# A change to a kernel

A Trainium2 kernel in raw Bass. Each change is traced through the code before it is run; then its result is given, and at the end why.

## The inputs

From the reference program:

~~~python
kernel_name = 'mk_prb_d1_jaxref_r2_206248'
_drawn_inputs = setup_inputs
def setup_inputs(seed: int=0):
    np.random.seed(seed)
    _w = jnp.asarray
    def _L0_attn_setup():
        import jax, jax.numpy as jnp
        import numpy as np
        B, L, E, H = (4, 2048, 512, 16)
        D = E // H
        EPS = 0.0001
        key = jax.random.key(seed)
        k1, k2, k3 = jax.random.split(key, 3)
        x = jax.random.normal(k1, (B, L, E), dtype=jnp.float32)
        W_qkv = jax.random.normal(k2, (E, 3 * E), dtype=jnp.float32) * (1.0 / np.sqrt(E))
        b_qkv = jnp.zeros((3 * E,), dtype=jnp.float32)
        W_out = jax.random.normal(k3, (E, E), dtype=jnp.float32) * (1.0 / np.sqrt(E))
        b_out = jnp.zeros((E,), dtype=jnp.float32)
        return {'x': x, 'W_qkv': W_qkv, 'b_qkv': b_qkv, 'W_out': W_out, 'b_out': b_out}
    _L0_attn_in = _L0_attn_setup()
    def _L0_ffn_setup():
        import jax, jax.numpy as jnp
        import numpy as np
        N_EXPERT_CAPACITY = 2
        key = jax.random.key(seed)
        k1, k2, k3, k4 = jax.random.split(key, 4)
        B, S, D, E, F = (8, 512, 512, 8, 1024)
        x = jax.random.normal(k1, (B, S, D), dtype=jnp.float32)
        choice_w = jax.random.uniform(k2, (E, D), dtype=jnp.float32, minval=-1.0, maxval=1.0) * (1.0 / np.sqrt(D))
        w1 = jax.random.uniform(k3, (E, D, F), dtype=jnp.float32, minval=-1.0, maxval=1.0) * (1.0 / np.sqrt(D))
        w2 = jax.random.uniform(k4, (E, F, D), dtype=jnp.float32, minval=-1.0, maxval=1.0) * (1.0 / np.sqrt(F))
        return {'x': x, 'choice_w': choice_w, 'w1': w1, 'w2': w2}
    _L0_ffn_in = _L0_ffn_setup()
    _d = {'L0_attn_x': _L0_attn_in['x'], 'L0_attn_W_qkv': _L0_attn_in['W_qkv'], 'L0_attn_b_qkv': _L0_attn_in['b_qkv'], 'L0_attn_W_out': _L0_attn_in['W_out'], 'L0_attn_b_out': _L0_attn_in['b_out'], 'L0_ffn_choice_w': _L0_ffn_in['choice_w'], 'L0_ffn_w1': _L0_ffn_in['w1'], 'L0_ffn_w2': _L0_ffn_in['w2']}
    _x0 = _d['L0_attn_x']
    _d['L0_attn_x'] = jax.random.normal(jax.random.fold_in(jax.random.key(seed), 1), (2, 4096, 512), dtype=_x0.dtype)
    del _x0
    return _d
def setup_inputs(seed=0):
    import zlib
    import numpy as np
    out = dict(_drawn_inputs(seed))
    spreads = {'L0_attn_b_qkv': (0.0, 0.1), 'L0_attn_b_out': (0.0, 0.1)}
    factors = {}
    for name, (base, spread) in spreads.items():
        noise = np.random.default_rng([zlib.crc32(name.encode()), seed]).standard_normal(out[name].shape)
        drawn = base * np.exp(spread * noise) if base else spread * noise
        out[name] = jnp.asarray(drawn.astype(out[name].dtype))
    for name, factor in factors.items():
        out[name] = (out[name] * factor).astype(out[name].dtype)
    return out
~~~

## The kernel

This version passes the check below. Parts that the changes do not touch are left out, as marked.

~~~python
from contextlib import ExitStack
import numpy as np
import concourse.bass as bass
from concourse import mybir
ALU = mybir.AluOpType
ACT = mybir.ActivationFunctionType
AX = mybir.AxisListType
F32 = mybir.dt.float32
F32R = mybir.dt.float32r
BF16 = mybir.dt.bfloat16
I32 = mybir.dt.int32
P = 128
B, L, D = 2, 4096, 512
H, HD = 16, 32
E, F = 8, 1024
CAP = L * 2 // E
KD = D // P
G = KD
HPG = P // HD
KF = F // P
BLK = 512
TPB = BLK // P
NBLK = L // BLK
NT = L // P
ROW = D + E
LN_EPS = 1e-5
NORM_EPS = 1e-4
UNITS = B * CAP // BLK
HALVES = CAP // BLK
# ... lines 30 to 36 stand in the diff
XN_TILES = B * NBLK * TPB
RES = 2
BASE = BLK
ROUTE = BITS + 4
C_IDENT, C_BLOCK, C_LOWER, C_IOTA, C_COS, C_SIN, C_EIGHT, C_TILE, C_PCOL, C_HEAD, C_END = np.cumsum(
    [0, P, P, P, P, NT, NT, 8, NT, 1, HPG]).tolist()
def constants():
# ... lines 44 to 57 left out
    bits = np.zeros((P, 2 * NT), np.int32)
# ... lines 59 to 61 left out
class Steps:
    def __init__(self, eng, sem):
        self.eng, self.sem, self.base, self.n, self.outer = eng, sem, 0, 0, []
    def did(self, ins):
        ins.then_inc(self.sem, 1)
        self.n += 1
    def wait(self):
        self.eng.wait_ge(self.sem, self.base + self.n)
    def enter(self, turn, per_turn):
        self.outer.append((self.base, self.n, per_turn))
        self.base, self.n = self.base + self.n + turn * per_turn, 0
    def leave(self, turns):
        base, n, per_turn = self.outer.pop()
        assert self.n == per_turn, f"{self.n} steps in a body of {per_turn}"
        self.base, self.n = base, n + turns * per_turn
def build(nc, x, w_qkv, b_qkv, w_out, b_out, choice_w, w1, w2, consts, bits, out, scratch):
    xf = x.rearrange("b l d -> (b l) d")
    of = out.rearrange("b l d -> (b l) d")
# ... lines 80 to 82 left out
    pieces, eights = cells.rearrange("(n c) -> n c", c=P), cells.rearrange("(n c) -> n c", c=E)
    with ExitStack() as ctx:
        def sem(name):
            return ctx.enter_context(nc.semaphore(name))
        def keep(name, shape, dt=F32):
            return ctx.enter_context(nc.sbuf_tensor(name, shape, dt))
        ps = ctx.enter_context(nc.psum_tensor("ps", [P, 8, 512], F32))
        con = keep("con", [P, C_END])
        bit = keep("bit", [P, 2 * NT], I32)
# ... lines 92 to 101 left out
        which = keep("which", [P, 1])
# ... lines 103 to 106 left out
        ident = con[:, C_IDENT:C_BLOCK]
        same_block = con[:, C_BLOCK:C_LOWER]
        earlier = con[:, C_LOWER:C_IOTA]
        with ExitStack() as early:
            def sb(name, shape, dt=F32):
                return early.enter_context(nc.sbuf_tensor(name, shape, dt))
# ... lines 113 to 115 left out
            wo_hi = sb("wo_hi", [P, KD, D], F32R)
            wo_lo = sb("wo_lo", [P, KD, D], F32R)
# ... lines 118 to 120 left out
            bk = sb("bk", [P, D])
            bv = sb("bv", [P, D])
# ... lines 123 to 126 left out
            work = sb("work", [P, 2, G, 132])
            xo = sb("xo", [P, 2 + RES, D])
            bo = sb("bo", [P, D])
            bq = sb("bq", [P, KD])
            logit = sb("logit", [P, NT, E])
# ... lines 132 to 141 stand in the diff
            thr = sb("thr", [P, 2], I32)
            cand = sb("cand", [P, 2], I32)
# ... lines 144 to 146 left out
        probE = route[:, 0, :].rearrange("p (e t) -> p e t", e=E)
        probT, mark = (route[:, i, :].rearrange("p (h c) -> p h c", h=2) for i in (1, 2))
        xT_raw = route[:, 0:2, :].rearrange("p a (k c) -> p (a k) c", c=P)
        x_half = (xo[:, 2:4, :], xo[:, 0:2, :])
        by_pe = {0: 0, 1: 1, NBLK: 2, NBLK + 1: 3}
# ... lines 152 to 157 stand in the diff
            return qT[:, part, L // 2:].rearrange("p (k d) -> p k d", k=KD)
        def q_part(pair, par):
            return pair[:, 1, :, :, :].rearrange("p g t c -> p (g t c)")[:, par * D:(par + 1) * D].rearrange(
                "p (g c) -> p g c", g=G)
        with ExitStack() as late:
            def sb(name, shape, dt=F32):
                return late.enter_context(nc.sbuf_tensor(name, shape, dt))
# ... lines 165 to 173 left out
            rows = sb("rows", [P, TPB, KD, P])
# ... lines 175 to 182 left out
        with ExitStack() as between:
            def sb(name, shape, dt=F32):
                return between.enter_context(nc.sbuf_tensor(name, shape, dt))
            sb("below_lists", [P, 2 * KD * (3 * D + E) + G * L + 2 * KD * D + KD * BLK])
# ... lines 187 to 194 stand in the diff
        xn_stored = [sem(f"xn_stored{s}") for s in range(2)]
        dve_steps = sem("dve_steps")
        wo_ready, wo_hi_ready = sem("wo_ready"), sem("wo_hi_ready")
        w_ready, w_hi_ready = sem("w_ready"), sem("w_hi_ready")
        var_ready, std_ready = sem("var_ready"), sem("std_ready")
        tr_done, xT_hi_ready, xT_ready = sem("tr_done"), sem("xT_hi_ready"), sem("xT_ready")
        mm_done, lg_read = sem("mm_done"), sem("lg_read")
        k_read, v_read = sem("k_read"), sem("v_read")
        q_read = sem("q_read")
        k_hi_ready, k_ready, vv_ready = sem("k_hi_ready"), sem("k_ready"), sem("vv_ready")
        kv_zero, kv_done = sem("kv_zero"), sem("kv_done")
        sums_ready = sem("sums_ready")
        q_hi_ready, q_ready, ctx_done = sem("q_hi_ready"), sem("q_ready"), sem("ctx_done")
        sin_ready, o_raw, o_ready = sem("sin_ready"), sem("o_raw"), sem("o_ready")
        otr_done, oT_hi_ready, oT_ready = sem("otr_done"), sem("oT_hi_ready"), sem("oT_ready")
        out_done, fin = sem("out_done"), sem("fin")
        base_in, base_ready = [sem(f"base_in{s}") for s in range(2)], sem("base_ready")
        out_stored = [sem(f"out_stored{s}") for s in range(RES)]
        soft_sub, soft_exp, prob_ready, prob_stored = sem("soft_sub"), sem("soft_exp"), sem("prob_ready"), sem("prob_stored")
# ... lines 214 to 231 left out
        def _(sp):
# ... lines 233 to 236 left out
            def store_normed(j, s):
                sp.wait_ge(xn_ready, j * TPB + (2 * s + 2))
                sp.dma_start(normed[bass.ds(j * BLK + 2 * s * P, 2 * P), :].rearrange("(t p) d -> p t d", p=P),
                             x_half[s]).then_inc(xn_stored[s], 16)
# ... lines 241 to 243 left out
            def load_pieces(j, s):
                for i in range(HPG):
                    sp.dma_start(
                        xn[i * HD:(i + 1) * HD, 2 * s:2 * s + 2, :].rearrange("r t (a c) -> r (t a) c", c=P),
                        normed[bass.ds(j * BLK + 2 * s * P, 2 * P), i * P:(i + 1) * P].rearrange(
                            "(t r) c -> r t c", r=HD)).then_inc(pieces_in[s], 16)
            def load_weights(part):
                if part == O:
                    sp.dma_start(raw_weights(part), w_out.rearrange("(k p) d -> p k d", p=P)).then_inc(w_in[part], 16)
                    return
                for i in range(HPG):
                    sp.dma_start(raw_weights(part)[i * HD:(i + 1) * HD, :, :],
                                 w_qkv[i * P:(i + 1) * P, part * D:(part + 1) * D].rearrange("(k j) d -> j k d", j=HD)
# ... lines 257 to 280 stand in the diff
                                 w1[bass.ds(e, 1), i * P:(i + 1) * P, :].rearrange("e (k p) f -> p (e k) f", p=HD)
                                 ).then_inc(w1_in, 16)
            def load_w2(e):
                sp.dma_start(w2_raw[:, :, :], w2[bass.ds(e, 1), :, :].rearrange("e (k p) d -> p (e k) d", p=P)
                             ).then_inc(w2_in, 16)
            for b in range(B):
                def next_x(j, s):
                    sp.wait_ge(xn_stored[s], j * 16)
                    load_x(j, s)
                def next_pieces(j, s):
                    sp.wait_ge(xn_stored[s], (j + 1) * 16)
                    apart(sp)
                    sp.wait_ge(xT_ready, (j - 1) * TPB + 2 * s + 2)
# ... lines 294 to 323 left out
                if b == B - 1:
                    sp.wait_ge(mm_done, AHEAD + B * NBLK * 12)
                    load_w1(0)
                    sp.wait_ge(q_ready, B * NT)
                    load_w2(0)
            with sp.Fori(0, E) as e:
                nxt_e = (e + 1) % E
                sp.wait_ge(w1_ready, (e + 1) * KF)
                load_w1(nxt_e)
                sp.wait_ge(w2_ready, (e + 1) * KF)
                load_w2(nxt_e)
            sp.wait_ge(w1_in, HPG * 16 * (E + 1))
            sp.wait_ge(w2_in, 16 * (E + 1))
            for s in range(2):
                sp.wait_ge(xn_stored[s], 16 * B * NBLK)
            for s in range(RES):
                sp.wait_ge(out_stored[s], 16 * B * NT // RES)
            sp.wait_ge(prob_stored, DMA_AHEAD + 16 * B)
            for b in range(B):
                sp.wait_ge(added[b], 16 * E * SLOT_TILES)
# ... lines 344 to 357 stand in the diff
                    rows[:, tt, a, :], None, pieces[:, :],
                    bass.IndirectOffsetOnAxis(ap=idx_row[:, b, tile, a:a + 1], axis=0)).then_inc(rows_in[tt], 16)
            def gather_gain(unit, tt):
                col = unit * TPB + tt
                nc.gpsimd.indirect_dma_start(gain[:, unit % 2, tt, :], None, eights[:, :],
                                             bass.IndirectOffsetOnAxis(ap=idx_gain[:, col:col + 1], axis=0)
                                             ).then_inc(gain_in[unit % 2], 16)
# ... lines 365 to 450 left out
        def _(act):
            def sqrt(j, s):
                act.wait_ge(var_ready, j * 2 + s + 1)
                nc.scalar.activation(std[:, :], var1[:, :], ACT.Sqrt).then_inc(std_ready, 1)
            def turned_hi(j, t, matmuls, bank=7):
                act.wait_ge(tr_done, by_pe[j] * TPB + t + 1)
                if matmuls is not None:
                    act.wait_ge(mm_done, AHEAD + matmuls)
                nc.scalar.copy(xT_hi[:, :, t * P:(t + 1) * P],
                               ps[:, bank, :].rearrange("p (k c) -> p k c", k=KD)).then_inc(xT_hi_ready, 1)
# ... lines 461 to 470 left out
            def first_unit(t):
                if t == 10:
                    act.wait_ge(w1_in, HPG * 16)
# ... lines 474 to 479 left out
            def q_weights(m):
                sl = slice(m * P, (m + 1) * P)
                nc.scalar.copy(wq_hi[:, :, sl], raw_weights(Q)[:, :, sl]).then_inc(w_hi_ready, 1)
            act.wait_ge(w_in[Q], HPG * 16)
            q_weights(0)
            turned_hi(0, 0, None, 4)
            turned_hi(0, 1, None, 5)
            act.wait_ge(ch_turned, 1)
            nc.scalar.copy(wq_hi[:, :, 3 * D:3 * D + E], ch).then_inc(ch_hi_ready, 1)
            q_weights(1)
            turned_hi(0, 2, None, 6)
# ... lines 491 to 499 stand in the diff
                    act.wait_ge(mm_done, AHEAD + n * 12 + products)
                    nc.scalar.activation(qT[:, m, bass.ds(i * BLK, BLK)], ps[:, bank, :], ACT.Relu,
                                         bias=bq[:, m:m + 1]).then_inc(q_read, 1)
                def k_high(n, t):
                    act.wait_ge(k_read, AHEAD + n * TPB + t + 1)
                    act.wait_ge(kv_done, AHEAD + n * TPB + max(t - 1, 0))
                    nc.scalar.activation(k_hi[:, t % 2, :], kf, ACT.Relu).then_inc(k_hi_ready, 1)
                def block(i):
                    n = b * NBLK + i
                    sqrt(n + 1, 0)
                    q_out(n, i, 0, 5, 1)
                    q_out(n, i, 1, 6, 2)
                    q_out(n, i, 2, 5, 3)
# ... lines 513 to 533 stand in the diff
                q_out(n_last, NBLK - 1, 0, 5, 1)
                for t in range(TPB):
                    if b < B - 1 and t < 2:
                        sqrt(n_last + 1, t)
                    k_high(n_last, t)
# ... lines 539 to 546 left out
                def step(t, ring):
# ... lines 548 to 553 left out
                    if t < NT:
                        act.wait_ge(ctx_done, b * NT + t + 1)
                        act.wait_ge(o_raw, AHEAD + b * NT + t)
                        nc.scalar.activation(work[:, 0, :, :], ps[:, 0:4, 132:264], ACT.Copy,
                                             scale=con[:, bass.ds(C_SIN + t, 1)]).then_inc(sin_ready, 1)
# ... lines 559 to 567 left out
                    elif t == NT:
                        for tt in range(TPB):
                            turned_hi(n_last + 1, tt, None, tt)
                    if t == 2:
                        act.wait_ge(xn_stored[1], 16 * min((b + 1) * NBLK + 1, B * NBLK))
                    if t >= 2:
                        held, uses = (t - 2) % RES, b * (NT // RES) + (t - 2) // RES
                        act.wait_ge(out_done, AHEAD + b * NT + t - 1)
                        if uses > 0:
# ... lines 577 to 583 stand in the diff
                        act.wait_ge(up_done, n * KF + m + 1)
                        act.wait_ge(h_ready, AHEAD + n * KF + max(m - 1, 0))
                        nc.scalar.activation(hf[:, m % 2, :], ps[:, m % 2, :], ACT.Silu).then_inc(silu_done, 1)
# ... lines 587 to 597 left out
                    for tt in range(TPB):
# ... lines 599 to 605 left out
                        if u == UNITS - 1:
                            if tt == 0:
                                act.wait_ge(w1_in, (e + 2) * (HPG * 16))
# ... lines 609 to 611 left out
        def _(dve):
            me = Steps(dve, dve_steps)
            def norm_stats(j, s):
                src = x_half[s]
                dve.wait_ge(x_in[s], (j + 1) * 16)
                for tt in range(2):
                    me.did(nc.vector.bn_stats(stats[:, tt, :], src[:, tt, :]))
# ... lines 619 to 639 stand in the diff
                        dve.wait_ge(tr_done, turn * TPB - 2 + 2 * s)
# ... lines 641 to 654 stand in the diff
                nc.vector.transpose(
                    xT_raw.rearrange("p k (a r) -> p a k r", a=HPG),
                    xn[:, t, :].rearrange("p (a k j) -> p a k j", a=HPG, k=KD)).then_inc(pieces_turned, 1)
            def pieces_lo(j, t):
                dve.wait_ge(xT_hi_ready, j * TPB + t + 1)
                sl = slice(t * P, (t + 1) * P)
                nc.vector.tensor_tensor(xT_lo[:, :, sl], xT_raw, xT_hi[:, :, sl].bitcast(F32),
                                        ALU.subtract).then_inc(xT_ready, 1)
            def turned_lo(j, t, bank=7):
                dve.wait_ge(xT_hi_ready, j * TPB + t + 1)
                sl = slice(t * P, (t + 1) * P)
                nc.vector.tensor_tensor(xT_lo[:, :, sl], ps[:, bank, :].rearrange("p (k c) -> p k c", k=KD),
                                        xT_hi[:, :, sl].bitcast(F32), ALU.subtract).then_inc(xT_ready, 1)
# ... lines 668 to 687 left out
            def list_tail(b, turn, copies, bank=4):
# ... lines 689 to 693 left out
                nc.vector.tensor_tensor(idx_quad[:, :, :],
                                        idx_v[:, :].rearrange("p (a t) -> p a t", a=1).to_broadcast([P, HPG, 8]),
                                        con[:, C_HEAD:C_END].rearrange("p (a t) -> p a t", t=1).to_broadcast([P, HPG, 8]),
                                        ALU.mult).then_inc(idx_known, 1)
# ... lines 698 to 702 left out
            def list_rows(b, turn, bank=4):
                dve.wait_ge(idx_spread, turn + 1)
                nc.vector.tensor_scalar(idx_row[:, b, :, :].rearrange("p t a -> p a t"),
                                        ps[:, bank, 32:64].rearrange("p (a t) -> p a t", a=HPG), float(KD), which[:, :],
                                        ALU.mult, ALU.add).then_inc(idx_ready, 1)
            def w1_low(m, ready):
                dve.wait_ge(w1_hi_ready, ready)
                sl = slice(m * P, (m + 1) * P)
                nc.vector.tensor_tensor(w1_lo[:, :, sl], w1_raw[:, :, sl], w1_hi[:, :, sl].bitcast(F32),
# ... lines 712 to 718 stand in the diff
                                    ).then_inc(rows_turned, 1)
            def rows_lo(unit, tt):
                dve.wait_ge(xi_hi_ready, unit * TPB + tt + 1)
                sl = slice(tt * P, (tt + 1) * P)
                nc.vector.tensor_tensor(xi_lo[:, :, sl], rowsT[:, tt % 2, :, :],
                                        xi_hi[:, :, sl].bitcast(F32), ALU.subtract).then_inc(xi_ready, 1)
# ... lines 725 to 736 left out
            def first_unit(t):
                if t in (17, 21, 25, 29):
                    rows_turn(0, (t - 17) // 4)
                elif t in (19, 23, 27, 31):
# ... lines 741 to 748 stand in the diff
                nc.vector.tensor_tensor(wq_lo[:, :, sl], raw_weights(Q)[:, :, sl], wq_hi[:, :, sl].bitcast(F32),
                                        ALU.subtract).then_inc(w_ready, 1)
            q_weights(0)
            turned_lo(0, 0, 4)
            turned_lo(0, 1, 5)
            dve.wait_ge(ch_hi_ready, 1)
            nc.vector.tensor_tensor(wq_lo[:, :, 3 * D:3 * D + E], ch, wq_hi[:, :, 3 * D:3 * D + E].bitcast(F32),
                                    ALU.subtract)
            q_weights(1)
# ... lines 758 to 764 stand in the diff
                nc.vector.tensor_tensor(lo[:, :, :], raw_weights(part), hi[:, :, :].bitcast(F32), ALU.subtract
                                        ).then_inc(w_ready, 1)
            def small_tables():
                dve.wait_ge(table_in, 2 * 16)
                me.did(nc.vector.tensor_tensor(quad[:, :], con[:, C_HEAD:C_END], con[:, C_EIGHT:C_EIGHT + HPG], ALU.mult))
                me.wait()
                me.did(nc.vector.tensor_reduce(which[:, :], quad[:, :], AX.X, ALU.add))
                me.did(nc.vector.tensor_reduce(fold[:, 0, :], ident.rearrange("p (a r) -> p r a", a=HPG), AX.X, ALU.add))
                me.wait()
                for i in range(1, HPG):
# ... lines 775 to 781 stand in the diff
                me.wait()
                apart(dve)
                def v_out(n, tile, t, products):
                    par = t % 2
                    dve.wait_ge(mm_done, AHEAD + n * 12 + products)
                    nc.vector.tensor_tensor(vf[:, :, 0:P].rearrange("p (a g) c -> p a g c", a=2),
                                            ps[:, 5:7, 0:HALF].rearrange("p a (g c) -> p a g c", c=P),
                                            bv[:, :].rearrange("p (a g c) -> p a g c", a=2, c=P),
                                            ALU.add).then_inc(v_read, 1)
                    nc.vector.tensor_copy(logit[:, bass.ds(tile, 1), :].rearrange("p t e -> p (t e)"),
                                          ps[:, 6, HALF:HALF + E]).then_inc(lg_read, 1)
                    dve.wait_ge(v_read, AHEAD + n * TPB + t + 1)
                    v = vf[:, :, 0:VW]
                    for trig, c in ((0, C_COS), (1, C_SIN)):
                        me.did(nc.vector.tensor_scalar(vv_hi[:, par, :, trig, 0:VW], v,
                                                       con[:, bass.ds(c + tile, 1)], None, ALU.mult))
                    me.wait()
                    for trig, c in ((0, C_COS), (1, C_SIN)):
                        last = nc.vector.scalar_tensor_tensor(
                            vv_lo[:, par, :, trig, 0:VW], v, con[:, bass.ds(c + tile, 1)],
                            vv_hi[:, par, :, trig, 0:VW].bitcast(F32), ALU.mult, ALU.subtract)
                    last.then_inc(vv_ready, 1)
                def k_out(n, t, products):
                    dve.wait_ge(mm_done, AHEAD + n * 12 + products)
                    nc.vector.tensor_tensor(kf, ps[:, 4, :], bk[:, :], ALU.add).then_inc(k_read, 1)
                def k_low(n, t):
                    par = t % 2
# ... lines 809 to 825 stand in the diff
                    me.enter(turn, N_BLOCK)
                    n = b * NBLK + turn + 1
                    for s in range(2):
# ... lines 829 to 838 stand in the diff
                    norm_half(n_last + 1, 0, 2)
                for t in range(TPB):
                    v_out(n_last, (NBLK - 1) * TPB + t, t, 2 * t + 2)
                    k_out(n_last, t, 2 * t + 3)
                    k_low(n_last, t)
# ... lines 844 to 847 left out
                def softmax_start():
                    me.did(nc.vector.tensor_reduce(top[:, :], logit[:, :, :], AX.X, ALU.max))
                    me.wait()
                    nc.vector.tensor_tensor(logit[:, :, :], logit[:, :, :],
                                            top[:, :].rearrange("p (t e) -> p t e", e=1).to_broadcast([P, NT, E]),
                                            ALU.subtract).then_inc(soft_sub, 1)
# ... lines 854 to 887 left out
                def count(s):
# ... lines 889 to 891 left out
                    for h in range(2):
                        last = nc.vector.tensor_scalar(mark[:, h, :], probT[:, h, :], cand[:, h:h + 1].bitcast(F32),
# ... lines 894 to 904 left out
                def rank_marks():
                    for h in range(2):
# ... lines 907 to 909 left out
                        last = nc.vector.tensor_scalar(equal[:, h, :], probT[:, h, :], t_h, None, ALU.is_equal, ALU.add,
# ... lines 911 to 960 left out
                def step(t, ring):
# ... lines 962 to 977 left out
                    if t < NT:
# ... lines 979 to 982 left out
                        me.wait()
                        o4 = o[:, :, 0:P].rearrange("p g (h c) -> p g h c", h=HPG)
                        r4 = rden[:, :, :].rearrange("p g (h c) -> p g h c", c=1).to_broadcast([P, G, HPG, HD])
                        nc.vector.tensor_tensor(o4, o4, r4, ALU.mult).then_inc(o_ready, 1)
# ... lines 987 to 992 left out
                    if t == NT + 1 and b < B - 1:
                        for tt in range(TPB):
                            turned_lo(n_last + 1, tt, tt)
                    if b == B - 1:
                        first_marks(t)
                        first_unit(t)
                stage2_steps(step)
# ... lines 1000 to 1007 stand in the diff
                    of_e = e + 1 if of_b == 0 else e
                    for m in range(KF):
# ... lines 1010 to 1013 left out
                        me.wait()
                        nc.vector.tensor_tensor(h_lo[:, m, :], hf[:, m % 2, :], h_hi[:, m, :].bitcast(F32),
                                                ALU.subtract).then_inc(h_ready, 1)
                        if u == 0:
                            dve.wait_ge(w2_hi_ready, e * KF + m + 1)
                            nc.vector.tensor_tensor(w2_lo[:, m, :], w2_raw[:, m, :], w2_hi[:, m, :].bitcast(F32),
                                                    ALU.subtract).then_inc(w2_ready, 1)
# ... lines 1021 to 1028 left out
                    for tt in range(TPB):
# ... lines 1030 to 1032 left out
                        if made and tt == 1:
                            list_rows(of_b, turn)
# ... lines 1035 to 1041 stand in the diff
                (a_hi, a_lo), (b_hi, b_lo) = lhs, rhs
                nc.tensor.matmul(dst, a_hi, b_hi, start=start, stop=False, skip_group_check=True)
                nc.tensor.matmul(dst, a_hi, b_lo, start=False, stop=False, skip_group_check=True)
                return nc.tensor.matmul(dst, a_lo, b_hi, start=False, stop=stop, skip_group_check=True)
            def pair(ab, *where):
                return tuple(a[where] for a in ab)
            xT, wq, wo = (xT_hi, xT_lo), (wq_hi, wq_lo), (wo_hi, wo_lo)
            al = slice(None)
            def turn_x(j, t, bank=7):
                pe.wait_ge(xp_ready, by_pe[j] * TPB + (t + 1))
                if bank == 7 and j > 0:
                    pe.wait_ge(xT_ready, j * TPB + t)
                for k in range(KD):
                    last = nc.tensor.transpose(ps[:, bank, k * P:(k + 1) * P], xn[:, t, k * P:(k + 1) * P], ident)
                last.then_inc(tr_done, 1)
            def make_list(turn, c):
                if c == 0:
                    pe.wait_ge(fin, AHEAD + B * NT)
                    pe.wait_ge(idx_ready, AHEAD + turn)
                pe.wait_ge(list_dve, turn * 4 + (c + 1))
                for j in range(8):
                    last = nc.tensor.matmul(ps[:, 4, 16:32], one_lo[:, c % 2, j, :], pay[:, c * 8 + j, :],
                                            start=(c == 0 and j == 0), stop=(c == 3 and j == 7),
                                            skip_group_check=True)
                last.then_inc(list_pe, 1)
            def spread(turn, bank=4):
                pe.wait_ge(idx_known, turn + 1)
# ... lines 1069 to 1071 left out
            def first_list(t):
                if t == 8:
                    pe.wait_ge(list_dve, 4)
                    for j in range(NT):
                        last = nc.tensor.matmul(ps[:, 7, 16:32], first_lo[:, j // 8, j % 8, :], first_pay[:, j, :],
                                                start=j == 0, stop=j == NT - 1, skip_group_check=True)
# ... lines 1078 to 1090 stand in the diff
            for b in range(B):
                def q_half(m, bank, half):
                    cols = slice(half * HALF, (half + 1) * HALF)
                    for k in range(KD):
                        last = product(ps[:, bank, cols], pair(wq, al, k, slice(m * P, (m + 1) * P)),
                                       pair(xT, al, k, cols), k == 0, k == KD - 1)
                    if half == 1:
                        last.then_inc(mm_done, 1)
                def q_rest(m, bank):
                    for k in range(KD):
                        last = product(ps[:, bank, :], pair(wq, al, k, slice(m * P, (m + 1) * P)),
                                       pair(xT, al, k, al), k == 0, k == KD - 1)
                    last.then_inc(mm_done, 1)
                def v_of(t):
                    tok = slice(t * P, (t + 1) * P)
                    for bank, cols in ((5, slice(2 * D, 2 * D + HALF)), (6, slice(2 * D + HALF, 3 * D + E))):
                        for k in range(KD):
                            last = product(ps[:, bank, 0:cols.stop - cols.start], pair(xT, al, k, tok),
                                           pair(wq, al, k, cols), k == 0, k == KD - 1)
                    last.then_inc(mm_done, 1)
                def k_of(t):
                    tok = slice(t * P, (t + 1) * P)
                    for k in range(KD):
                        last = product(ps[:, 4, :], pair(xT, al, k, tok), pair(wq, al, k, slice(D, 2 * D)),
                                       k == 0, k == KD - 1)
                    last.then_inc(mm_done, 1)
                def kv(n, t):
# ... lines 1118 to 1120 left out
                    for g in range(G):
                        cols = slice(g * P, (g + 1) * P)
                        last = product(ps[:, g, 0:2 * VW].rearrange("p (a c) -> p a c", a=2),
# ... lines 1124 to 1132 left out
                def block(n, first):
# ... lines 1134 to 1146 left out
                    for t in range(TPB):
                        if t == 0:
                            if first:
                                pe.wait_ge(w_ready, KD + 1)
                            pe.wait_ge(q_read, AHEAD + n * KD + 3)
                        else:
# ... lines 1153 to 1160 stand in the diff
                            pe.wait_ge(q_read, AHEAD + n * KD + 4)
# ... lines 1162 to 1169 stand in the diff
                    pe.wait_ge(v_read, AHEAD + (n + 1) * TPB)
                    q_half(0, 5, 0)
                    kv(n, TPB - 1)
                block(b * NBLK, True)
                with pe.Fori(1, NBLK - 1) as i:
# ... lines 1175 to 1197 left out
                def step(t, ring):
                    par = ring % 2
                    if t < NT:
# ... lines 1201 to 1203 left out
                        for g in range(G):
                            last = product(ps[:, g, 0:264].rearrange("p (a c) -> p a c", a=2), (qh[:, g, :], ql[:, g, :]),
                                           (sum_hi[:, g, :, :], sum_lo[:, g, :, :]), True, True)
                        last.then_inc(ctx_done, 1)
                    if t == 0:
                        exchange(0)
                        for h in range(2):
                            last = nc.tensor.transpose(ps[:, 7, h * P:(h + 1) * P],
# ... lines 1212 to 1226 left out
                    if t >= 1 and not (t > NT):
# ... lines 1228 to 1233 left out
                        for g in range(G):
                            last = nc.tensor.transpose(ps[:, 6, g * P:(g + 1) * P], work[:, 1, g, 0:P], ident)
# ... lines 1236 to 1240 left out
                    if t >= 2:
# ... lines 1242 to 1246 left out
                        for k in range(KD):
                            last = product(ps[:, 5 - par, :], pair((k_hi, k_lo), al, par, slice(k * P, (k + 1) * P)),
                                           pair(wo, al, k, al), k == 0, k == KD - 1)
                        last.then_inc(out_done, 1)
# ... lines 1251 to 1254 left out
                    if t == NT + 1:
                        exchange(BITS + 3)
# ... lines 1257 to 1263 stand in the diff
                    pe.wait_ge(xT_ready, (n_last + 1) * TPB + TPB)
                    pe.wait_ge(fin, AHEAD + (b + 1) * NT - 1)
            xi, w1s, w2s, hs = (xi_hi, xi_lo), (w1_hi, w1_lo), (w2_hi, w2_lo), (h_hi, h_lo)
            with pe.Fori(0, E) as e:
                for u in range(UNITS):
                    n = e * UNITS + u
                    pe.wait_ge(xi_ready, (n + 1) * TPB)
                    for m in range(KF):
# ... lines 1272 to 1274 left out
                        for k in range(KD):
                            last = product(ps[:, m % 2, :], pair(w1s, al, k, slice(m * P, (m + 1) * P)),
                                           pair(xi, al, k, al), k == 0, k == KD - 1)
                        last.then_inc(up_done, 1)
                        if u % HALVES == 0 and m >= 4:
                            make_list(e * B + (u // HALVES + 1), m - 4)
                    for tt in range(TPB):
                        pe.wait_ge(y_ready, AHEAD + n * TPB + max(tt - 1, 0))
                        for k in range(KF):
# ... lines 1284 to 1287 left out
                            last = product(ps[:, 2 + tt % 2, :], pair(hs, al, k, slice(tt * P, (tt + 1) * P)),
# ... lines 1289 to 1294 left out
def kernel(**inputs):
# ... lines 1296 to 1299 left out
    table, bits = constants()
# ... lines 1301 to 1308 left out
~~~

## The check

Each version is built for the chip and then run in the instruction-level simulator with its race detector on. The run must end, and the outputs must be finite and agree with the reference within bounds. A version can fail by a data race, a semaphore race, a deadlock, NaN or inf, wrong values, a read of memory that it has not written, or a refusal by the build. The simulator fills memory that was never written with NaN and refuses most reads of bytes that still belong to an earlier tile. The race detector takes semaphore waits and drains, with what follows from them, as order. Queue order serves between TensorE's matmuls and transposes, except in the row-tile case below; on another engine it does not order a compute instruction's write after an earlier compute instruction's read, whatever the distance. It also counts as data races, when nothing orders them, two engines on one PSUM bank and 32-partition quadrant, reads included; two matmuls from different row tiles of one tiling mode into one bank and quadrant; and two Pool instructions in which different Q7 cores both read or both write the same 16 partitions, the cores being counted from each operand's start partition. A wait on an engine's compute instruction covers its earlier compute instructions. Most reads of SBUF or PSUM bytes last written under another tensor's name are refused, padding included.

## Change 1, to the kernel above

~~~diff
--- before.py
+++ after.py
@@ -30,7 +30,7 @@
 SLOT_TILES = CAP // P
 BITS = 30
 VW = P + 2
-CON_LOADS = 4
+CON_LOADS = 3
 HALF = D // 2
 Q, K, V, O = range(4)
 AHEAD, DMA_AHEAD = 1, 16
@@ -132,10 +132,10 @@
             prob = sb("prob", [P, NT, E])
             route = sb("route", [P, 3, 2 * P])
             stats = sb("stats", [P, 2, 6])
-            mv = sb("mv", [P, 2, 2])
+            mv = sb("mv", [P, 2, 2, 2])
             var1 = sb("var1", [P, 2])
             std = sb("std", [P, 2])
-            rstd = sb("rstd", [P, 2])
+            rstd = sb("rstd", [P, 2, 2])
             newt = sb("newt", [P, 2])
             rden = sb("rden", [P, G, HPG])
             top = sb("top", [P, NT])
@@ -152,6 +152,7 @@
         kf = work[:, 0, :, :].rearrange("p g c -> p (g c)")[:, 0:D]
         vf = work[:, 1, :, :]
         ch_rows = kf[0:E, :]
+        ch_perm = work[0:E, 1, :, :].rearrange("p g c -> p (g c)")[:, 0:D]
         ch = ps[:, 3, 512 - KD * E:].rearrange("p (k e) -> p k e", k=KD)
         sum_hi, sum_lo = vv_hi[:, 0, :, :, :], vv_lo[:, 0, :, :, :]
         def raw_weights(part):
@@ -187,8 +188,9 @@
             first_lo = sb("first_lo", [P, 4, 8, P], BF16)
             first_hi = sb("first_hi", [P, NT, 8], BF16)
             first_pay = sb("first_pay", [P, NT, 16], BF16)
-        table_in, con_in = sem("table_in"), sem("con_in")
+        ident_in, table_in, con_in, bo_in = sem("ident_in"), sem("table_in"), sem("con_in"), sem("bo_in")
         w_in = [sem(f"w{part}_in") for part in "qkvo"]
+        ch_perm_ready = sem("ch_perm_ready")
         ch_in, ch_turned, ch_hi_ready = sem("ch_in"), sem("ch_turned"), sem("ch_hi_ready")
         x_in, xn_ready = [sem(f"x_in{s}") for s in range(2)], sem("xn_ready")
         xp_ready, pieces_in, pieces_turned = sem("xp_ready"), [sem(f"pieces_in{s}") for s in range(2)], sem("pieces_turned")
@@ -257,24 +259,21 @@
                                  ).then_inc(w_in[part], 16)
             load_x(0, 0)
             load_x(0, 1)
-            sp.dma_start(con[:, :], consts).then_inc(table_in, 16)
-            sp.dma_start(bit[:, :], bits).then_inc(table_in, 16)
+            sp.dma_start(ident, consts[:, C_IDENT:C_BLOCK]).then_inc(ident_in, 16)
+            sp.dma_start(ch_rows, choice_w[:, :]).then_inc(ch_in, 16)
             load_weights(Q)
-            with nc.allow_non_contiguous_dma("router rows in the order of the pieces"):
-                for k in range(KD):
-                    sp.dma_start(ch_rows[:, k * P:(k + 1) * P].rearrange("e (i j) -> e i j", j=HD),
-                                 choice_w.rearrange("e (i k j) -> e k i j", i=HPG, k=KD)[:, k, :, :]
-                                 ).then_inc(ch_in, 16)
+            sp.dma_start(con[:, C_BLOCK:C_END], consts[:, C_BLOCK:C_END]).then_inc(table_in, 16)
             load_weights(V)
             with nc.allow_non_contiguous_dma("small transposed load"):
                 sp.dma_start(bq[:, :], b_qkv[0:D].rearrange("(m p) -> p m", p=P)).then_inc(con_in, 16)
-            for n, dst in ((1, bk), (2, bv)):
+            for n, dst in ((2, bv), (1, bk)):
                 sp.dma_start(dst[:, :], b_qkv[n * D:(n + 1) * D].rearrange("(a d) -> a d", a=1).to_broadcast([P, D])
                              ).then_inc(con_in, 16)
-            sp.dma_start(bo[:, :], b_out.rearrange("(a d) -> a d", a=1).to_broadcast([P, D])).then_inc(con_in, 16)
             load_weights(K)
             store_normed(0, 0)
             store_normed(0, 1)
+            sp.dma_start(bit[:, :], bits).then_inc(table_in, 16)
+            sp.dma_start(bo[:, :], b_out.rearrange("(a d) -> a d", a=1).to_broadcast([P, D])).then_inc(bo_in, 16)
             def load_w1(e):
                 for i in range(HPG):
                     sp.dma_start(w1_raw[i * HD:(i + 1) * HD, :, :],
@@ -344,14 +343,19 @@
         @block.gpsimd
         def _(pool):
             nc.gpsimd.memset(zero[:, :], 0.0)
-            pool.wait_ge(table_in, 2 * 16)
+            pool.wait_ge(ch_in, 16)
+            nc.gpsimd.tensor_copy(ch_perm.rearrange("e (k i j) -> e i k j", k=KD, i=HPG),
+                                  ch_rows.rearrange("e (i k j) -> e i k j", k=KD, i=HPG)).then_inc(ch_perm_ready, 1)
+            pool.wait_ge(table_in, 16)
             nc.gpsimd.tensor_copy(iota_bf[:, :], con[:, C_IOTA:C_COS]).then_inc(kv_zero, 1)
             pool.wait_ge(w_in[O], 16)
-            nc.gpsimd.tensor_copy(wo_hi[:, :, :], raw_weights(O)).then_inc(wo_hi_ready, 1)
-            pool.wait_ge(wo_hi_ready, 1)
-            nc.gpsimd.tensor_tensor(wo_lo[:, :, :], raw_weights(O), wo_hi[:, :, :].bitcast(F32), ALU.subtract
-                                    ).then_inc(wo_ready, 1)
-            pool.wait_ge(con_in, CON_LOADS * 16)
+            for k in range(KD):
+                nc.gpsimd.tensor_copy(wo_hi[:, k, :], raw_weights(O)[:, k, :]).then_inc(wo_hi_ready, 1)
+            for k in range(KD):
+                pool.wait_ge(wo_hi_ready, k + 1)
+                nc.gpsimd.tensor_tensor(wo_lo[:, k, :], raw_weights(O)[:, k, :], wo_hi[:, k, :].bitcast(F32), ALU.subtract
+                                        ).then_inc(wo_ready, 1)
+            pool.wait_ge(bo_in, 16)
             def gather_piece(unit, tt, a):
                 b, tile = unit // HALVES, unit % HALVES * TPB + tt
                 nc.gpsimd.indirect_dma_start(
@@ -491,9 +495,10 @@
             turned_hi(0, 3, None, 7)
             q_weights(2)
             q_weights(3)
-            for part in (V, K):
+            def kv_weights(part):
                 act.wait_ge(w_in[part], HPG * 16)
                 nc.scalar.copy(wq_hi[:, :, part * D:(part + 1) * D], raw_weights(part)).then_inc(w_hi_ready, 1)
+            kv_weights(V)
             act.wait_ge(con_in, CON_LOADS * 16)
             for b in range(B):
                 def q_out(n, i, m, bank, products):
@@ -513,21 +518,27 @@
                     sqrt(n + 1, 1)
                     q_out(n, i, 3, 4, 4)
                     for t in range(TPB):
+                        k_high(n, t)
                         pieces_hi(b * (NBLK - 2) + i - 1, t)
-                        k_high(n, t)
                 def first_block(n):
                     q_out(n, 0, 0, 5, 1)
                     q_out(n, 0, 1, 6, 2)
+                    if n == 0:
+                        kv_weights(K)
                     q_out(n, 0, 2, 5, 3)
                     q_out(n, 0, 3, 4, 4)
                     sqrt(n + 1, 0)
-                    for t in range(TPB):
-                        turned_hi(n + 1, t, n * 12 + (2 * t + 6))
-                        k_high(n, t)
-                        if t == 0:
-                            sqrt(n + 1, 1)
+                    k_high(n, 0)
+                    sqrt(n + 1, 1)
+                    k_high(n, 1)
+                    turned_hi(n + 1, 0, n * 12 + 6)
+                    k_high(n, 2)
+                    turned_hi(n + 1, 1, n * 12 + 8)
+                    turned_hi(n + 1, 2, n * 12 + 10)
+                    k_high(n, 3)
+                    turned_hi(n + 1, 3, n * 12 + 12)
                 first_block(b * NBLK)
-                act.wait_ge(wo_ready, 1)
+                act.wait_ge(wo_ready, KD)
                 with act.Fori(1, NBLK - 1) as i:
                     block(i)
                 n_last = (b + 1) * NBLK - 1
@@ -577,7 +588,7 @@
                             act.wait_ge(out_stored[held], uses * 16)
                         nc.scalar.copy(xo[:, held, :], ps[:, 5 - par, :]).then_inc(fin, 1)
                 stage2_steps(step)
-            with act.Fori(0, E) as e:
+            for e in range(E):
                 for u in range(UNITS):
                     n = e * UNITS + u
                     for m in range(KF):
@@ -619,21 +630,26 @@
                 me.wait()
                 apart(dve)
                 for tt in range(2):
-                    me.did(nc.vector.bn_aggr(mv[:, tt, :], stats[:, tt, :]))
-                me.wait()
-                nc.vector.tensor_scalar(var1[:, :], mv[:, :, 1], LN_EPS, None, ALU.add).then_inc(var_ready, 1)
-            def norm_rows(j, s, turn=None):
+                    me.did(nc.vector.bn_aggr(mv[:, s, tt, :], stats[:, tt, :]))
+                me.wait()
+                nc.vector.tensor_scalar(var1[:, :], mv[:, s, :, 1], LN_EPS, None, ALU.add).then_inc(var_ready, 1)
+            def norm_store(s):
+                src = x_half[s]
+                for tt in range(2):
+                    nc.vector.tensor_scalar(src[:, tt, :], src[:, tt, :], mv[:, s, tt, 0:1], rstd[:, s, tt:tt + 1],
+                                            ALU.subtract, ALU.mult).then_inc(xn_ready, 1)
+            def norm_rows(j, s, turn=None, store=True):
                 src = x_half[s]
                 dve.wait_ge(std_ready, j * 2 + s + 1)
-                me.did(nc.vector.reciprocal(rstd[:, :], std[:, :]))
-                me.wait()
-                me.did(nc.vector.tensor_tensor(newt[:, :], rstd[:, :], rstd[:, :], ALU.mult))
+                me.did(nc.vector.reciprocal(rstd[:, s, :], std[:, :]))
+                me.wait()
+                me.did(nc.vector.tensor_tensor(newt[:, :], rstd[:, s, :], rstd[:, s, :], ALU.mult))
                 me.wait()
                 me.did(nc.vector.tensor_tensor(newt[:, :], newt[:, :], var1[:, :], ALU.mult))
                 me.wait()
                 me.did(nc.vector.tensor_scalar(newt[:, :], newt[:, :], -0.5, 1.5, ALU.mult, ALU.add))
                 me.wait()
-                me.did(nc.vector.tensor_tensor(rstd[:, :], rstd[:, :], newt[:, :], ALU.mult))
+                me.did(nc.vector.tensor_tensor(rstd[:, s, :], rstd[:, s, :], newt[:, :], ALU.mult))
                 me.wait()
                 if turn is not None:
                     if turn > 0:
@@ -641,14 +657,13 @@
                     for tt in range(2):
                         nc.vector.tensor_scalar(
                             xn[:, 2 * s + tt, :].rearrange("p (k i j) -> p i k j", k=KD, i=HPG),
-                            src[:, tt, :].rearrange("p (i k j) -> p i k j", k=KD, i=HPG), mv[:, tt, 0:1],
-                            rstd[:, tt:tt + 1], ALU.subtract, ALU.mult).then_inc(xp_ready, 1)
-                for tt in range(2):
-                    nc.vector.tensor_scalar(src[:, tt, :], src[:, tt, :], mv[:, tt, 0:1], rstd[:, tt:tt + 1],
-                                            ALU.subtract, ALU.mult).then_inc(xn_ready, 1)
-            def norm_half(j, s, turn=None):
+                            src[:, tt, :].rearrange("p (i k j) -> p i k j", k=KD, i=HPG), mv[:, s, tt, 0:1],
+                            rstd[:, s, tt:tt + 1], ALU.subtract, ALU.mult).then_inc(xp_ready, 1)
+                if store:
+                    norm_store(s)
+            def norm_half(j, s, turn=None, store=True):
                 norm_stats(j, s)
-                norm_rows(j, s, turn)
+                norm_rows(j, s, turn, store)
             def turn_pieces(n, turns, t):
                 dve.wait_ge(pieces_in[t // 2], (turns + 1) * (HPG * 16))
                 dve.wait_ge(mm_done, AHEAD + n * 12 + (2 * t + 6))
@@ -712,7 +727,7 @@
                                         ALU.subtract).then_inc(w1_ready, 1)
             def rows_turn(unit, tt):
                 dve.wait_ge(rows_in[tt], (unit + 1) * 64)
-                if tt >= 2 or not isinstance(unit, int):
+                if tt >= 2 or unit > 0:
                     dve.wait_ge(xi_ready, unit * TPB + tt - 1)
                 nc.vector.transpose(rowsT[:, tt % 2, :, :].rearrange("p k (a r) -> p a k r", a=HPG),
                                     rows[:, tt, :, :].rearrange("p a (k j) -> p a k j", k=KD)
@@ -741,8 +756,8 @@
                     rows_lo(0, (t - 19) // 4)
                 elif t in (24, 26, 28, 30):
                     w1_low((t - 24) // 2, (t - 24) // 2 + 1)
-            norm_half(0, 0, 0)
-            norm_half(0, 1, 0)
+            norm_half(0, 0, 0, False)
+            norm_half(0, 1, 0, False)
             def q_weights(m):
                 dve.wait_ge(w_hi_ready, m + 1)
                 sl = slice(m * P, (m + 1) * P)
@@ -758,7 +773,9 @@
             turned_lo(0, 2, 6)
             turned_lo(0, 3, 7)
             q_weights(2)
+            norm_store(0)
             q_weights(3)
+            norm_store(1)
             for step, part in enumerate((V, K)):
                 dve.wait_ge(w_hi_ready, KD + step + 1)
                 hi, lo = (a[:, :, part * D:(part + 1) * D] for a in (wq_hi, wq_lo))
@@ -775,7 +792,8 @@
                     me.did(nc.vector.tensor_copy(fold[:, i, :], fold[:, 0, :]))
                 nc.vector.memset(rank_lo[:, :, E:E + 1, :], -1.0)
                 nc.vector.memset(rank_hi[:, :, E:E + 1, :], -1.0)
-            N_BLOCK, N_EXPERT = 2 * 9 + 2 * TPB, 42
+            N_BLOCK = 2 * 9 + 2 * TPB
+            dve.wait_ge(table_in, 16)
             for b in range(B):
                 me.did(nc.vector.memset(vf[:, :, P:P + 1], 1.0))
                 me.did(nc.vector.memset(vf[:, :, P + 1:VW], 0.0))
@@ -809,17 +827,18 @@
                     dve.wait_ge(k_hi_ready, n * TPB + t + 1)
                     nc.vector.scalar_tensor_tensor(k_lo[:, par, :], kf, 0.0, k_hi[:, par, :].bitcast(F32),
                                                    ALU.max, ALU.subtract).then_inc(k_ready, 1)
-                def tile_out(n, i, t):
-                    v_out(n, i * TPB + t, t, 2 * t + 5)
-                    k_out(n, t, 2 * t + 6)
-                    turned_lo(n + 1, t)
-                    k_low(n, t)
                 n_first = b * NBLK
                 norm_half(n_first + 1, 0, 2 * b + 1)
-                tile_out(n_first, 0, 0)
-                norm_half(n_first + 1, 1, 2 * b + 1)
-                for t in range(1, TPB):
-                    tile_out(n_first, 0, t)
+                for t in range(TPB):
+                    if t == TPB - 1:
+                        turned_lo(n_first + 1, t - 1)
+                    v_out(n_first, t, t, 2 * t + 5)
+                    k_out(n_first, t, 2 * t + 6)
+                    if t >= 1:
+                        turned_lo(n_first + 1, t if t == TPB - 1 else t - 1)
+                    k_low(n_first, t)
+                    if t == 0:
+                        norm_half(n_first + 1, 1, 2 * b + 1)
                 if b == 0:
                     small_tables()
                 with dve.Fori(0, NBLK - 2) as turn:
@@ -829,10 +848,10 @@
                         norm_half(n + 1, s)
                     for t in range(TPB):
                         v_out(n, (turn + 1) * TPB + t, t, 2 * t + 5)
+                        k_out(n, t, 2 * t + 6)
                         turn_pieces(n, b * (NBLK - 2) + turn, t)
-                        k_out(n, t, 2 * t + 6)
+                        k_low(n, t)
                         pieces_lo(n + 1, t)
-                        k_low(n, t)
                     me.leave(NBLK - 2)
                 n_last = (b + 1) * NBLK - 1
                 if b < B - 1:
@@ -1000,8 +1019,7 @@
                 rank_split()
             for m in range(4, KF):
                 w1_low(m, m + 1)
-            with dve.Fori(0, E) as e:
-                me.enter(e, N_EXPERT)
+            for e in range(E):
                 for u in range(UNITS):
                     n = e * UNITS + u
                     made, of_b, turn = u % HALVES == 0, (u // HALVES + 1) % B, e * B + (u // HALVES + 1)
@@ -1035,7 +1053,6 @@
                         if u == UNITS - 1:
                             for m in (2 * tt, 2 * tt + 1):
                                 w1_low(m, e * KF + (KF + m + 1))
-                me.leave(E)
         @block.tensor
         def _(pe):
             def product(dst, lhs, rhs, start, stop):
@@ -1078,13 +1095,13 @@
                     last.then_inc(list_pe, 4)
                 elif t == 10:
                     spread(0, 7)
-            pe.wait_ge(table_in, 2 * 16)
+            pe.wait_ge(ident_in, 16)
             for t in range(TPB):
                 turn_x(0, t, 4 + t)
                 if t == 1:
-                    pe.wait_ge(ch_in, KD * 16)
+                    pe.wait_ge(ch_perm_ready, 1)
                     for k in range(KD):
-                        last = nc.tensor.transpose(ch[:, k, :], ch_rows[:, k * P:(k + 1) * P], ident[0:E, 0:E])
+                        last = nc.tensor.transpose(ch[:, k, :], ch_perm[:, k * P:(k + 1) * P], ident[0:E, 0:E])
                     last.then_inc(ch_turned, 1)
             pe.wait_ge(w_ready, 1)
             pe.wait_ge(xT_ready, 2)
@@ -1153,8 +1170,8 @@
                             pe.wait_ge(v_read, AHEAD + n * TPB + t)
                             pe.wait_ge(lg_read, AHEAD + n * TPB + t)
                         v_of(t)
-                        if first and t in (0, TPB - 1):
-                            turn_x(n + 1, t)
+                        if first and t == TPB - 1:
+                            turn_x(n + 1, t - 1)
                         if t == 0:
                             if first:
                                 pe.wait_ge(w_ready, KD + 2)
@@ -1162,8 +1179,8 @@
                         else:
                             pe.wait_ge(k_read, AHEAD + n * TPB + t)
                         k_of(t)
-                        if first and t in (1, 2):
-                            turn_x(n + 1, t)
+                        if first and t >= 1:
+                            turn_x(n + 1, t if t == TPB - 1 else t - 1)
                         if t >= 1:
                             kv(n, t - 1)
                     pe.wait_ge(xT_ready, (n + 1) * TPB + 2)
@@ -1257,7 +1274,7 @@
                         for h in range(2):
                             last = nc.tensor.transpose(ps[:, 7, h * P:(h + 1) * P], mark[:, h, :], ident)
                         last.then_inc(route_pe, 1)
-                pe.wait_ge(wo_ready, 1)
+                pe.wait_ge(wo_ready, KD)
                 pe.wait_ge(sums_ready, b + 1)
                 stage2_steps(step)
                 if b < B - 1:
~~~

### Trace

1. Hunks in order.
 - `CON_LOADS` 4→3.
 - `mv` and `rstd` gain a half index `s`.
 - `ch_perm` is new: partitions 0–7 of `work[:,1]`.
 - New semaphores `ident_in`, `bo_in`, `ch_perm_ready`.
 - SP start: `con` is loaded in two DMAs (`ident_in`, `table_in`), the router rows in one, and `bit` and `bo` move behind `store_normed`.
 - Pool: router permutation, `table_in` wait of 16, `wo` in KD pieces.
 - ACT: K weights move into `first_block`; `k_high` and `turned_hi`/`pieces_hi` are reordered; the expert loop is unrolled.
 - DVE: `norm_store` is split off; turn order changes; `table_in` wait of 16; expert loop unrolled without `enter`/`leave`.
 - PE: `ident_in`, `ch_perm_ready`, turned tiles moved one step later, `wo_ready` at KD.

2. Space: `mv` grows from 16 to 32 bytes per partition and `rstd` from 8 to 16. This is small, and the total cannot be formed from the printed lines.

3. Router permutation. Input `"e (i k j) -> e i k j"` and output `"e (k i j) -> e i k j"` are both [8,4,4,32]. Element (k,i,j) of `ch_perm` holds element (i,k,j) of the row, as the removed four DMAs did. Pool works SBUF to SBUF from partition 0, which is legal. Is the region overwritten early? `ch_perm` is flat 0:512 of `work[:,1]`, which overlaps `vf[:, :, P:VW]`. The DVE memsets come after `dve.wait_ge(ch_hi_ready, 1)`; that follows ACT's `ch_turned` wait, which follows the PE reads. The read of `ch_rows` is ordered before the `kf` write by the same chain. `ch_in` receives one 16 and is waited at 16. Closed.

4. `con_in`: three DMAs remain (`bq`, `bv`, `bk`), and 3*16=48 is the full total. `bo` has its own `bo_in`, waited at 16 by Pool. DVE reads `bv` after `mm_done` of products that PE starts behind `q_read`, which ACT gives after `con_in`. Closed.

5. `ident_in`: one DMA, one wait of 16, before `turn_x(0,...)`. Later PE use of `ident` follows in queue order. Closed.

6. `table_in`. Two DMAs increment it by 16 each:
 `sp.dma_start(con[:, C_BLOCK:C_END], ...).then_inc(table_in, 16)` and, later, `sp.dma_start(bit[:, :], bits).then_inc(table_in, 16)`.
 Earlier every printed waiter took the full 32. Now Pool has `pool.wait_ge(table_in, 16)` before reading `con[:, C_IOTA:C_COS]`, and DVE has `dve.wait_ge(table_in, 16)` before reading the cosine and sine columns. `small_tables` still waits 32.
 Can the `bit` increments meet the wait of 16? That depends on whether `con` is known to have landed before `bit` is issued.

7. Between the two DMAs SP issues weights and biases and runs `store_normed(0, 0)` and `store_normed(0, 1)`, which wait `xn_ready` at 2 and 4. Backward from there:
 - `xn_ready` 1–4 come from `norm_store(0)` and `norm_store(1)` on DVE.
 - Before them DVE waits `x_in`, `std_ready`, `w_hi_ready` 1–4, `xT_hi_ready` 1–4 and `ch_hi_ready`.
 - `w_hi_ready` 1–4 need `w_in[Q]`; `xT_hi_ready` needs `tr_done`, which PE gives after `ident_in` and `xp_ready`.
 - `ch_hi_ready` needs `ch_turned`, then `ch_perm_ready`. Pool gives that before it reaches its own `table_in` wait.
 - DVE's own `table_in` wait stands after both `norm_store` calls and after the V and K remainders.
 No printed wait in this chain follows the completion of the `con` DMA.

8. Does the SP queue itself order the two completions? The Trainium skill's DMA page says completion is not FIFO per issuing engine, and that two DMAs in flight on one semaphore let a wait pass on the later DMA's early engine completions. With `con` lacking one engine's +1 and `bit` having given one, the count is 16 while part of `con` is unwritten. So the two waits of 16 can be met by different increments. With 32 this could not occur, since 32 is the total. The order in which SP issues them does not close the question.

9. Are other split counts affected in the same way? `w_in[part]` is waited at its total. `w1_in` and `w2_in` are reloaded only after `w1_ready` or `w2_ready`, which follow the earlier full count. `xn_stored[s]` and `x_in[s]` alternate by waits. Only `table_in` has an intermediate wait with a second DMA not held behind the first.

10. `norm_store` deferred. `norm_stats(0,1)` writes `mv[:,1]` and `rstd[:,1]`, leaving the half-0 values intact. `var1` and `std` are shared, but half 0 has finished with them: `me.wait()` after the last Newton step precedes the second half. SP's stores wait for the counts. Closed.

11. K weights on ACT. DVE blocks on `w_hi_ready` KD+2=6 until ACT passes `q_out` with products 1 and 2. PE makes these from the Q weights and `xT_ready`, all given by DVE before that block. PE's third product needs `q_read`, which ACT gives. No cycle appears. K's raw area begins at column L//2 in `qT`, and block 0 writes columns 0–511.

12. First block on bank 7. PE order is v0 k0, v1 k1 turn0 kv0, v2 k2 turn1 kv1, v3 turn2 k3 turn3 kv2. ACT: k_high0, k_high1, hi0 (6), k_high2, hi1 (8), hi2 (10), k_high3, hi3 (12). DVE: lo0 after `k_out`(1), lo1 after `k_out`(2), lo2 before `v_out`(3), lo3 after `k_out`(3).
 turn2 waits for lo1 and turn3 for lo2 through `xT_ready, j * TPB + t`. `k_high`(2) needs kv0, which precedes `v_of(2)` on PE. hi2 needs turn2, which stands behind `v_of(3)`, freed by `v_out`(2). hi3 needs mm 12 from `k_of(3)`, whose `k_read` came from `k_out`(2). No cycle, and each tile of `xT_hi` is overwritten after its last product.

13. Middle block, turn 3, t=1: DVE `k_out`, `turn_pieces`, `k_low`, `pieces_lo`; ACT `k_high`, then `pieces_hi`. `k_high` needs only `k_read` and an earlier `kv`; `pieces_hi` needs the turned piece issued before `k_low`. The orders agree.

14. `wo_ready` rises once per k, so KD=4 is the total, and each remainder waits `k + 1` high parts. The unrolled expert loops give n=0 first and n=E*UNITS-1 last, the same counts as the loop form. `rows_turn` with `unit > 0` gives the wait to every later unit and only tiles 2 and 3 to unit 0, as before. Nothing found.

15. Weighing. The one fault found is the wait of 16 on `table_in`, shared by the `con` and `bit` DMAs with no order between their completions (steps 6–8). It does not depend on values and is met first at Pool's `iota_bf` copy. Stale `con` bytes would be its consequence, but the wait itself is the first thing a detector can name. A pass would require the detector to treat DMAs of one queue as completing in order. Forecast: a semaphore race on `table_in`.

Verdict before the run: it fails with a semaphore race (chance of passing: 20 in 100).

### Result

The version failed with a semaphore race.

~~~text
SemaphoreRace: SP (I-95) increments semaphore 101:table_in from 16 to 32 and is not ordered after Pool (I-422)'s wait for it >= 16, which can be met by SP (I-79) (incremented it to 16) and also by this update: on hardware the wait may pass after either.
~~~

## Trying a fix

Steps 6 to 8 found this fault. Pool (I-422) is the wait of 16 before the `iota_bf` copy, SP (I-79) the `con` load, SP (I-95) the later `bit` load on `table_in`. The `bit` load must be ordered after the `con` increments; that also covers DVE's wait of 16.

~~~diff
--- before.py
+++ after.py
@@ -273,4 +273,5 @@
             store_normed(0, 0)
             store_normed(0, 1)
+            sp.wait_ge(table_in, 16)
             sp.dma_start(bit[:, :], bits).then_inc(table_in, 16)
             sp.dma_start(bo[:, :], b_out.rearrange("(a d) -> a d", a=1).to_broadcast([P, D])).then_inc(bo_in, 16)
~~~

SP now issues the `bit` load only after the `con` load has given all 16, so its increments follow the ones that both waits of 16 count. The total stays 32, so `small_tables` and any left-out waiter of 32 keep their count. The new wait needs only a DMA that SP issued earlier, so it adds no cycle and no space. The remaining risk is a second fault hidden by the first, in the reordered blocks or left-out lines. Chance of passing: 82 in 100.

The patched version passed the check.

The run confirms that `sp.wait_ge(table_in, 16)` clears the race and uncovers no second fault; the patched version was not run on a chip. It is a cure that keeps the whole change. The `bit` load, and SP's later issues, now wait for the `con` load to land. "The `bit` load must be ordered after the `con` increments" is too strong: ordering it after the two waits of 16 would also serve.

## Why change 1 failed

For a wait for at least a count, an increment that the wait did not count is safe when it is ordered after the wait, or after the increments that the wait counted. The `bit` update was ordered after neither. Before the change the printed waits on `table_in` asked for 32, the total, so no update was left over to meet them.

A chip is exposed as well. The Trainium skill's DMA page says that a wait can pass on a later DMA's early engine completions. Pool could then copy unfinished `con[:, C_IOTA:C_COS]` into `iota_bf`. How often is not known.

The trace in hindsight. The forecast was right, by the real cause. Step 6 found the shared count, step 7 showed that no printed wait between the two DMAs follows the `con` load, and step 8 rejected SP's issue order.

Step 9 drew the right line: `x_in[s]`, `xn_stored[s]`, `w1_in` and `w2_in` also have waits below their totals and later DMAs, but there the later DMA is held back by other waits.

Step 10 has a slip: `norm_stats(0, 1)` writes `mv[:, 1]` but not `rstd[:, 1]`, which `norm_rows(0, 1)` writes. Its conclusion stands, since both use the half index `s`.

The patched version keeps the orders of steps 11 to 13, and it passed the check.

To carry over. Where a wait asks for less than the total that its semaphore receives, check that every increment it does not count is ordered after that wait, or after the increments that it counts; for DMAs, issue order on one queue does not supply this.
